# A change to a kernel

A Trainium2 kernel in Tile for eight cores. Each change is traced through the code before it is run; then its result is given, and at the end why.

## The inputs

From the reference program:

~~~python
kernel_name = 'mk_decoder_postln_d1_seqx_r8_105677'
~~~

The reference program's inputs, by name, type and shape, before any split over the cores:

~~~text
x: bfloat16 [32, 128, 128]
ctx_1024: bfloat16 [32, 128, 128]
L0_attn_wq: bfloat16 [16, 128, 8]
L0_attn_bq: bfloat16 [16, 1, 8]
L0_attn_wk: bfloat16 [16, 128, 8]
L0_attn_bk: bfloat16 [16, 1, 8]
L0_attn_wv: bfloat16 [16, 128, 8]
L0_attn_bv: bfloat16 [16, 1, 8]
L0_attn_wo: bfloat16 [128, 128]
L0_attn_bo: bfloat16 [128]
L0_xattn_Wk: bfloat16 [8, 8]
L0_xattn_Wq: bfloat16 [8, 8]
L0_xattn_Wv: bfloat16 [8, 8]
L0_xattn_Wo: bfloat16 [128, 128]
L0_ffn_W1: bfloat16 [512, 128]
L0_ffn_b1: bfloat16 [512]
L0_ffn_W2: bfloat16 [128, 512]
L0_ffn_b2: bfloat16 [128]
~~~

## The kernel

This version passes the check below.

~~~python
import numpy as np
import ml_dtypes
from concourse import mybir
import concourse.bass as bass
from concourse.libnrt import PhysicalAddress, get_dma_mask_from_physical, logical_to_physical_core_id
BF = mybir.dt.bfloat16
F32 = mybir.dt.float32
F16 = mybir.dt.float16
ACT = mybir.ActivationFunctionType
ALU = mybir.AluOpType
AX = mybir.AxisListType
SQ8 = float(1.0 / np.sqrt(8.0))
EPS = 1e-5
def input_shard_spec():
    s = ("core_a", "core_b", "hbm")
    return {"x": (s, None, None), "ctx_1024": (s, None, None)}
def _consts():
    p = np.arange(128)
    ident = np.eye(128, dtype=np.float32)
    blk = ((p[:, None] // 8) == (p[None, :] // 8)).astype(np.float32)
    mask4 = (((p[:, None] // 8) % 4) == np.arange(4)[None, :]).astype(np.float32)
    cb = np.concatenate([ident, blk], axis=1).astype(ml_dtypes.bfloat16)
    cf = np.concatenate([ident, mask4], axis=1).astype(np.float32)
    return cb, cf
def kernel(tc, ins, outs):
    nc = tc.nc
    x, ctx = ins["x"], ins["ctx_1024"]
    out = outs[0]
    cb_np, cf_np = _consts()
    cb_d = nc.inline_tensor(cb_np, name="cb_tab")
    cf_d = nc.inline_tensor(cf_np, name="cf_tab")
    from contextlib import ExitStack
    es = ExitStack()
    cst = es.enter_context(tc.sbuf_pool(name="cst", bufs=1))
    wk2 = es.enter_context(tc.sbuf_pool(name="wk2", bufs=2))
    wk4 = es.enter_context(tc.sbuf_pool(name="wk4", bufs=4))
    ps_s = es.enter_context(tc.psum_pool(name="ps_s", bufs=2))
    ps_m = es.enter_context(tc.psum_pool(name="ps_m", bufs=1))
    def T(shape, dt, name):
        return cst.tile(shape, dt, name=name)
    x_sb = T([128, 4, 128], BF, "x_sb")
    ctx_sb = T([128, 4, 128], BF, "ctx_sb")
    blk_sb = T([128, 128], BF, "blk_sb")
    idf_sb = T([128, 128], F32, "idf_sb")
    mask4 = T([128, 4], F32, "mask4")
    wq_sb = T([128, 16, 8], BF, "wq_sb")
    wk_sb = T([128, 16, 8], BF, "wk_sb")
    w16 = T([16, 2, 128, 8], BF, "w16")
    wv_sb = T([128, 16, 8], BF, "wv_sb")
    bv_sb = T([128, 128], BF, "bv_sb")
    wo_sb = T([128, 128], BF, "wo_sb")
    xwo_sb = T([128, 128], BF, "xwo_sb")
    xw8 = T([8, 3, 8], BF, "xw8")
    w1_sb = T([128, 4, 128], BF, "w1_sb")
    b1_sb = T([128, 4], BF, "b1_sb")
    w2_sb = T([128, 512], BF, "w2_sb")
    b2_sb = T([128, 128], BF, "b2_sb")
    rows = T([128, 3, 128], BF, "rows")
    E0 = T([128, 512], BF, "E0")
    idb_t = T([128, 128], BF, "idb")
    idb = idb_t[:]
    idf = idf_sb[:]
    blk = blk_sb[:]
    PE_, ACT_, DVE_, POOL_, SP_ = (mybir.EngineType.PE, mybir.EngineType.Activation, mybir.EngineType.DVE,
                                   mybir.EngineType.Pool, mybir.EngineType.SP)
    def psb(shape, dt, name):
        return ps_s.tile(shape, dt, name=name, tag="s")
    M = [ps_m.tile([128, 512], F32, name=f"M{i}") for i in range(4)]
    def bfv(i, lo, n):
        return M[i][:, lo:lo + n // 2].bitcast(BF)
    ms = tc.manual_schedule(engines={PE_, ACT_, DVE_})
    ms.__enter__()
    ms2 = tc.manual_schedule(engines={POOL_, SP_})
    ms2.__enter__()
    nc.vector.memset(rows[:], 0.0)
    xr = x[:, :, :].rearrange("b t d -> t b d")
    nc.sync.dma_start(x_sb[:, 0:1, :], xr[:, 0:1, :])
    nc.sync.dma_start(w16[:, 0], ins["L0_attn_wq"][:, :, :])
    nc.sync.dma_start(w16[:, 1], ins["L0_attn_wk"][:, :, :])
    for i, nm in enumerate(("L0_attn_bq", "L0_attn_bk")):
        nc.sync.dma_start(rows[0:1, i, :], ins[nm][:, :, :].rearrange("h o e -> o (h e)"))
    nc.sync.dma_start(x_sb[:, 1:4, :], xr[:, 1:4, :])
    nc.sync.dma_start(wv_sb[:], ins["L0_attn_wv"][:, :, :].rearrange("h d e -> d h e"))
    nc.sync.dma_start(bv_sb[:], ins["L0_attn_bv"][:, :, :].rearrange("h o e -> (h o e)").partition_broadcast(128))
    nc.sync.dma_start(wo_sb[:], ins["L0_attn_wo"][:, :])
    nc.sync.dma_start(rows[0:1, 2, :], ins["L0_attn_bo"][:].unsqueeze(0))
    nc.sync.dma_start(xw8[:, 0, :], ins["L0_xattn_Wk"][:, :])
    nc.sync.dma_start(xw8[:, 1, :], ins["L0_xattn_Wq"][:, :])
    nc.sync.dma_start(xw8[:, 2, :], ins["L0_xattn_Wv"][:, :])
    nc.sync.dma_start(ctx_sb[:], ctx[:, :, :].rearrange("b t d -> t b d"))
    nc.sync.dma_start(blk_sb[:], cb_d[:, 128:256])
    nc.sync.dma_start(xwo_sb[:], ins["L0_xattn_Wo"][:, :])
    nc.sync.dma_start(w1_sb[:], ins["L0_ffn_W1"][:, :].rearrange("(c p) d -> p c d", p=128))
    nc.sync.dma_start(w2_sb[:], ins["L0_ffn_W2"][:, :])
    nc.sync.dma_start(idf_sb[:], cf_d[:, 0:128])
    nc.sync.dma_start(b1_sb[:], ins["L0_ffn_b1"][:].rearrange("(c p) -> p c", p=128))
    nc.sync.dma_start(b2_sb[:], ins["L0_ffn_b2"][:].partition_broadcast(128))
    warm = T([128, 1], F32, "warm")
    nc.vector.memset(warm[:], 0.0)
    nc.vector.memset(E0[:], 0.0)
    nc.vector.memset(E0[0:1, 0:384], 1.0)
    wdump = T([128, 1], F32, "wdump")
    nc.scalar.activation(wdump[:], warm[:], ACT.Exp)
    nc.gpsimd.memset(idb, 0.0)
    nc.gpsimd.affine_select(out=idb, in_=idb, compare_op=ALU.not_equal, fill=1.0, base=0,
                            pattern=[[-1, 128]], channel_multiplier=1)
    nhalf = T([128, 4], F32, "nhalf")
    nc.gpsimd.memset(nhalf[:], -0.5)
    eps4 = T([128, 4], F32, "eps4")
    nc.gpsimd.memset(eps4[:], EPS)
    V9 = T([128, 4, 16, 9], BF, "V9")
    C9 = T([128, 4, 16, 9], BF, "C9")
    nc.gpsimd.memset(V9[:, :, :, 8:9], 1.0)
    nc.gpsimd.memset(C9[:, :, :, 8:9], 1.0)
    ally = [T([128, 8, 256], BF, f"ally{j}") for j in range(2)]
    r127 = T([2, 128], F32, "r127")
    nc.gpsimd.memset(r127[:], 1.0 / 127.0)
    neg = T([128, 512], F16, "neg")
    nc.gpsimd.memset(neg[:], -1536.0)
    c1536 = T([128, 1], F32, "c1536")
    nc.gpsimd.memset(c1536[:], 1536.0)
    c0255 = T([128, 2], F32, "c0255")
    nc.gpsimd.memset(c0255[:, 0:1], 0.0)
    nc.gpsimd.memset(c0255[:, 1:2], 255.0)
    wq2 = wq_sb[:].rearrange("p h e -> p (h e)")
    wk2_ = wk_sb[:].rearrange("p h e -> p (h e)")
    wv2 = wv_sb[:].rearrange("p h e -> p (h e)")
    xT = T([128, 512], BF, "xT")
    Qm = T([128, 4, 512], BF, "Qm")
    QT = T([128, 256], BF, "QT")
    KT = T([128, 512], BF, "KT")
    woT = T([128, 128], BF, "woT")
    uwq = M[0][:, 0:64].bitcast(BF).rearrange("p (e h) -> p e h", e=8)
    uwk = M[1][:, 0:64].bitcast(BF).rearrange("p (e h) -> p e h", e=8)
    def filler(t, n, w=512):
        for _ in range(n):
            nc.tensor.matmul(t[:, 0:w], E0[:, 384:512], E0[:, 0:w], start=True, stop=True)
    filler(M[3], 2)
    b0 = slice(0, 128)
    b1 = slice(128, 256)
    b13 = slice(128, 512)
    nc.tensor.transpose(bfv(2, 0, 128), x_sb[:, 0, :], idb)
    for i, uw in enumerate((uwq, uwk)):
        for e in range(8):
            nc.tensor.transpose(uw[:, e, :], w16[:, i, :, e], idb[0:16, 0:16])
    ua = M[2][:, 128:256]
    ub = M[0][:, 128:256]
    nc.vector.tensor_reduce(mask4[:], idb.rearrange("p (g j e) -> p j g e", g=4, j=4), AX.XY, ALU.add)
    nc.vector.tensor_copy(xT[:, b0], bfv(2, 0, 128))
    nc.vector.tensor_copy(wq_sb[:], uwq.rearrange("d e h -> d h e"))
    nc.scalar.activation(wk_sb[:], uwk.rearrange("d e h -> d h e"), ACT.Copy)
    nc.tensor.matmul(ua, wq2, xT[:, b0], start=True, stop=False)
    nc.tensor.matmul(ua, rows[:, 0, :], E0[:, b0], start=False, stop=True)
    nc.tensor.matmul(ub, wk2_, xT[:, b0], start=True, stop=False)
    nc.tensor.matmul(ub, rows[:, 1, :], E0[:, b0], start=False, stop=True)
    def qmask(o, src):
        nc.vector.tensor_tensor(o, src.unsqueeze(1).to_broadcast([128, 4, 128]),
                                mask4[:].unsqueeze(2).to_broadcast([128, 4, 128]), ALU.mult)
    qmask(Qm[:, :, b0], ua)
    nc.scalar.activation(KT[:, b0], ub, ACT.Copy)
    for b in range(1, 4):
        nc.tensor.transpose(bfv(3, 0, 384)[:, 128 * (b - 1):128 * b], x_sb[:, b, :], idb)
    nc.scalar.activation(xT[:, b13], bfv(3, 0, 384), ACT.Copy)
    KKm = T([128, 4, 512], BF, "KKm")
    x1 = T([128, 4, 128], BF, "x1")
    x1T = T([128, 4, 128], BF, "x1T")
    x2 = T([128, 4, 128], F32, "x2")
    stat = T([128, 2, 3], F32, "stat")
    wo2T = T([128, 128], BF, "wo2T")
    PT, units, On, OT, Ysb, rd, mv, rs = {}, {}, {}, {}, {}, {}, {}, {}
    def S(k):
        n, u = k // 2, k % 2
        t = units[k] = psb([128, 2, 4, 128], F32, "sc")
        bs = slice(128 * (n % 4), 128 * (n % 4) + 128)
        if n < 4:
            for g in (2 * u, 2 * u + 1):
                r = slice(32 * g, 32 * g + 32)
                nc.tensor.matmul(t[:, g % 2], KT[r, bs], Qm[r, :, bs], start=True, stop=True, tile_position=(32 * g, 0))
        else:
            for j in range(4):
                for g in (2 * u, 2 * u + 1):
                    r = slice(32 * g, 32 * g + 32)
                    nc.tensor.matmul(t[:, g % 2, j, :], KKm[r, j, bs], x1T[r, n - 4, :], start=True, stop=True,
                                     tile_position=(32 * g, 0))
    def Ex(k):
        n, u = k // 2, k % 2
        PT[n, u] = wk4.tile([128, 8, 128], BF, name="PT", tag="PT")
        nc.scalar.activation(PT[n, u][:].rearrange("p h q -> p (h q)"),
                             units[k][:].rearrange("p a h q -> p (a h q)"), ACT.Exp, scale=SQ8)
    def AV(n, u):
        Vn = V9 if n < 4 else C9
        for h in range(8 * u, 8 * u + 8):
            nc.tensor.matmul(M[n % 2][:, 9 * h:9 * h + 9], PT[n, u][:, h % 8, :], Vn[:, n % 4, h, :],
                             start=True, stop=True)
    def O(n):
        return M[n % 2][:, 0:144].rearrange("p (h e) -> p h e", e=9)
    rdall = T([128, 8, 16], F32, "rdall")
    def recip(n):
        nc.vector.reciprocal(rdall[:, n, :], O(n)[:, :, 8])
    def omul(n):
        On[n] = wk2.tile([128, 16, 8], BF, name="On", tag="On")
        nc.vector.tensor_tensor(On[n][:], O(n)[:, :, 0:8], rdall[:, n, :].unsqueeze(2).to_broadcast([128, 16, 8]), ALU.mult)
    def OTt(n):
        nc.tensor.transpose(bfv(2 + n % 2, 320, 128), On[n][:].rearrange("p h e -> p (h e)"), idb)
    def OTc(n):
        OT[n] = wk2.tile([128, 128], BF, name="OT", tag="OT")
        nc.vector.tensor_copy(OT[n][:], bfv(2 + n % 2, 320, 128))
    def Yp(n):
        return M[2 + n % 2][:, 0:128]
    def WO(n):
        Y = Yp(n)
        if n < 4:
            nc.tensor.matmul(Y, E0[:, 0:128], rows[:, 2, :], start=True, stop=False)
            nc.tensor.matmul(Y, xT[:, 128 * n:128 * n + 128], idb, start=False, stop=False)
            nc.tensor.matmul(Y, OT[n][:], woT[:], start=False, stop=True)
        elif n < 7:
            nc.tensor.matmul(Y, OT[n][:], wo2T[:], start=True, stop=True)
        else:
            nc.tensor.matmul(Y, x1T[:, n - 4, :], idb, start=True, stop=False)
            nc.tensor.matmul(Y, OT[n][:], wo2T[:], start=False, stop=True)
    Yv = {}
    def yadd(n):
        if n < 4 or n == 7:
            Yv[n] = Yp(n)
        else:
            Ysb[n] = wk2.tile([128, 128], F32, name="Ysb", tag="Ysb")
            nc.vector.tensor_tensor(Ysb[n][:], Yp(n), x1[:, n - 4, :], ALU.add)
            Yv[n] = Ysb[n][:]
    sts, ves, mms = {}, {}, {}
    def bns(n):
        sts[n] = wk2.tile([128, 6], F32, name="st", tag="st")
        nc.vector.bn_stats(sts[n][:], Yv[n])
    def bna(n):
        mv[n] = wk2.tile([128, 2], F32, name="mv", tag="mv")
        nc.vector.bn_aggr(mv[n][:], sts[n][:])
    ve_t = {}
    def vep_v(n):
        ve_t[n] = wk2.tile([128, 1], F32, name="ve", tag="ve")
        nc.vector.tensor_scalar(ve_t[n][:], mv[n][:, 1:2], EPS, None, ALU.add)
    def vep_p(n):
        rs[n] = wk2.tile([128, 1], F32, name="rs", tag="rs")
        nc.gpsimd.tensor_tensor(rs[n][:], ve_t[n][:], nhalf[:, 0:1], ALU.pow)
    def lnorm(n):
        if n < 4:
            nc.vector.tensor_scalar(x1[:, n, :], Yv[n], mv[n][:, 0:1], rs[n][:, 0:1], ALU.subtract, ALU.mult)
        else:
            eng = nc.gpsimd if n < 7 else nc.vector
            eng.tensor_scalar(x2[:, n - 4, :], Yv[n], mv[n][:, 0:1], rs[n][:, 0:1], ALU.subtract, ALU.mult)
    def mmx(n):
        mms[n] = wk2.tile([128, 2], F32, name="mm", tag="mm")
        nc.vector.tensor_reduce(mms[n][:, 0:1], Yv[n], AX.X, ALU.max)
        nc.vector.tensor_reduce(mms[n][:, 1:2], Yv[n], AX.X, ALU.min)
    def stt(n):
        nc.vector.tensor_scalar(stat[:, :, 2], mms[n][:], mv[n][:, 0:1], rs[n][:, 0:1], ALU.subtract, ALU.mult)
    def xTt(n):
        nc.tensor.transpose(bfv(2 + n % 2, 256, 128), x1[:, n, :], idb)
    def xTc(n):
        nc.vector.tensor_copy(x1T[:, n, :], bfv(2 + n % 2, 256, 128))
    def qk(w, o, i, lo, hi):
        nc.tensor.matmul(o, w, xT[:, lo:hi], start=True, stop=False)
        nc.tensor.matmul(o, rows[:, i, :], E0[:, 0:hi - lo], start=False, stop=True)
    def q_side():
        nc.vector.tensor_copy(QT[:], M[2][:, 0:256])
    def q_mask(b):
        for j in range(4):
            o, i_ = Qm[:, j, 128 * b:128 * b + 128], QT[:, 128 * b - 256:128 * b - 128]
            if b == 2 and j >= 2:
                nc.vector.tensor_scalar(o, i_, mask4[:, j:j + 1], None, ALU.mult)
            else:
                nc.gpsimd.tensor_scalar(o, i_, mask4[:, j:j + 1], 0.0, ALU.mult, ALU.add)
    def v_side_pe():
        for b in range(4):
            nc.tensor.matmul(M[1][:, 128 * b:128 * b + 128], xT[:, 128 * b:128 * b + 128], wv2, start=True, stop=True)
    def v_side():
        nc.vector.tensor_tensor(V9[:, :, :, 0:8], M[1][:].rearrange("p (b h e) -> p b h e", b=4, e=8),
                                bv_sb[:].rearrange("p (h e) -> p h e", e=8).unsqueeze(1).to_broadcast([128, 4, 16, 8]),
                                ALU.add)
    def wo_side():
        nc.tensor.transpose(bfv(0, 0, 128), wo_sb[:], idb)
        nc.vector.tensor_copy(woT[:], bfv(0, 0, 128))
    cT = T([128, 512], BF, "cT")
    w8 = T([8, 3, 16, 8], BF, "w8")
    id8 = T([8, 16, 8], BF, "id8")
    BDM2 = T([128, 2, 128], BF, "BDM2")
    BDM, BDv = BDM2[:, 0, :], BDM2[:, 1, :]
    KKT = T([128, 512], BF, "KKT")
    xwoT = T([128, 128], BF, "xwoT")
    r2 = lambda ap: ap.rearrange("p h e -> p (h e)")
    bc = lambda ap, n: ap.unsqueeze(1).to_broadcast([8, n, 8])
    def c_side_pool():
        nc.gpsimd.tensor_copy(id8[:], bc(idb[0:8, 0:8], 16))
        for i in range(3):
            nc.gpsimd.tensor_copy(w8[:, i], bc(xw8[:, i, :], 16))
    def c9_pool():
        for b in range(4):
            nc.gpsimd.tensor_copy(C9[:, b, :, 0:8], ctx_sb[:, b, :].rearrange("p (h e) -> p h e", e=8))
    def c_side():
        cub = bfv(3, 0, 512)
        for b in range(4):
            nc.tensor.transpose(cub[:, 128 * b:128 * b + 128], ctx_sb[:, b, :], idb)
        nc.tensor.matmul(M[3][:, 256:384], r2(w8[:, 0]), r2(w8[:, 1]), start=True, stop=True)
        nc.tensor.matmul(M[3][:, 384:512], r2(id8[:]), r2(w8[:, 2]), start=True, stop=True)
        nc.vector.tensor_tensor(BDM2[:], M[3][:, 256:512].rearrange("p (i c) -> p i c", i=2),
                                blk.unsqueeze(1).to_broadcast([128, 2, 128]), ALU.mult)
        nc.vector.tensor_copy(cT[:], cub)
    def KK():
        nc.tensor.matmul(M[1][:], BDM, cT[:], start=True, stop=True)
    def KKc():
        nc.vector.tensor_copy(KKT[:], M[1][:])
    def KKmask(eng, c, j):
        if eng is nc.vector:
            eng.tensor_scalar(KKm[:, j, c], KKT[:, c], mask4[:, j:j + 1], None, ALU.mult)
        else:
            eng.tensor_scalar(KKm[:, j, c], KKT[:, c], mask4[:, j:j + 1], 0.0, ALU.mult, ALU.add)
    def xwo_1():
        nc.tensor.transpose(bfv(3, 384, 128), xwo_sb[:], idb)
        nc.vector.tensor_copy(xwoT[:], bfv(3, 384, 128))
    def xwo_2():
        nc.tensor.matmul(M[3][:, 128:256], BDv, xwoT[:], start=True, stop=True)
        nc.vector.tensor_copy(wo2T[:], M[3][:, 128:256])
    wm = T([128, 2], F32, "wm")
    wmm = T([2, 1], F32, "wmm")
    wmd = T([2, 2], F32, "wmd")
    sw = T([128, 2], F32, "sw")
    isw = T([128, 2], F32, "isw")
    b1f = T([128, 4], F32, "b1f")
    wsrc = (w1_sb[:].rearrange("p c d -> p (c d)"), w2_sb[:])
    wqa = [T([128, 512], F16, f"wqa{i}") for i in range(2)]
    wqT = [T([128, 4, 128], BF, f"wqT{i}") for i in range(2)]
    wm4 = T([128, 2, 4], F32, "wm4")
    def wq_max(i, k):
        nc.vector.tensor_reduce(wm4[:, i, k:k + 1], wsrc[i][:, 128 * k:128 * k + 128], AX.X, ALU.max,
                                apply_absolute_value=True)
    idf2 = T([128, 2, 128], F32, "idf2")
    def idf2_pool():
        for i in range(2):
            nc.gpsimd.tensor_scalar(idf2[:, i, :], idf, (1.0 - 2.0 * i) / 255.0, 0.0, ALU.mult, ALU.add)
    def b1cast():
        nc.vector.tensor_copy(b1f[:], b1_sb[:])
    nc.gpsimd.tensor_copy(id8[:], bc(idb[0:8, 0:8], 16))
    lo_h, hi_h, all_h = slice(0, 256), slice(256, 512), slice(0, 512)
    tasks = {}
    def task(name, eng, dur, fn, deps=(), rd=(), wr=()):
        tasks[name] = (eng, dur, fn, tuple(deps), tuple(rd), tuple(wr))
    V, P, A, E = "V", "P", "A", "E"
    def pev(name, dpe, fpe, dv, fv, bank, deps=(), vdeps=(), eng=V):
        task(name, E, dpe, fpe, deps, wr=[bank])
        task(name + "c", eng, dv, fv, [name, *vdeps], rd=[bank])
    pev("k1", .22, lambda: qk(wk2_, M[1][:, 128:256], 1, 128, 256),
        .2, lambda: nc.vector.tensor_copy(KT[:, b1], M[1][:, 128:256]), "M1")
    pev("q1", .22, lambda: qk(wq2, M[0][:, 256:384], 0, 128, 256),
        .6, lambda: qmask(Qm[:, :, b1], M[0][:, 256:384]), "M0")
    pev("k23", .5, lambda: qk(wk2_, M[3][:, 0:256], 1, 256, 512),
        .33, lambda: nc.vector.tensor_copy(KT[:, 256:512], M[3][:, 0:256]), "M3")
    pev("q23", .5, lambda: qk(wq2, M[2][:, 0:256], 0, 256, 512), .33, q_side, "M2")
    pev("v", .45, v_side_pe, .6, v_side, "M1", deps=["k1c"])
    pev("wo", .11, lambda: nc.tensor.transpose(bfv(0, 0, 128), wo_sb[:], idb),
        .13, lambda: nc.vector.tensor_copy(woT[:], bfv(0, 0, 128)), "M0", deps=["q1c"])
    def qm(b, j):
        o, i_ = Qm[:, j, 128 * b:128 * b + 128], QT[:, 128 * b - 256:128 * b - 128]
        if b == 2 and j >= 2:
            nc.vector.tensor_scalar(o, i_, mask4[:, j:j + 1], None, ALU.mult)
        else:
            nc.gpsimd.tensor_scalar(o, i_, mask4[:, j:j + 1], 0.0, ALU.mult, ALU.add)
    for b in (2, 3):
        for j in range(4):
            dv = b == 2 and j >= 2
            task(f"qm{b}{j}", V if dv else P, .16 if dv else .34, lambda b=b, j=j: qm(b, j), ["q23c"])
    for i in range(3):
        task(f"w8{i}", P, .23, lambda i=i: nc.gpsimd.tensor_copy(w8[:, i], bc(xw8[:, i, :], 16)), [f"dma{i}"])
        task(f"dma{i}", "D", 1.2 + .4 * i, lambda: None)
    task("dmac", "D1", 3.6, lambda: None)
    task("dmaw", "D2", 4.5, lambda: None)
    cub = bfv(3, 0, 512)
    def ctxT():
        for b in range(4):
            nc.tensor.transpose(cub[:, 128 * b:128 * b + 128], ctx_sb[:, b, :], idb)
    def BDpe():
        nc.tensor.matmul(M[3][:, 256:384], r2(w8[:, 0]), r2(w8[:, 1]), start=True, stop=True)
        nc.tensor.matmul(M[3][:, 384:512], r2(id8[:]), r2(w8[:, 2]), start=True, stop=True)
    pev("ctx", .43, ctxT, .33, lambda: nc.vector.tensor_copy(cT[:], cub), "M3", deps=["k23c", "dmac"])
    pev("BD", .3, BDpe, .34, lambda: nc.vector.tensor_tensor(
        BDM2[:], M[3][:, 256:512].rearrange("p (i c) -> p i c", i=2),
        blk.unsqueeze(1).to_broadcast([128, 2, 128]), ALU.mult), "M3", deps=["k23c", "w80", "w81", "w82", "dmac"])
    pev("KK", .43, KK, .6, KKc, "M1", deps=["vc", "ctxc", "BDc"])
    for j in (2, 3):
        task(f"Km{j}", V, .26, lambda j=j: KKmask(nc.vector, slice(0, 512), j), ["KKc"])
    for h_ in range(2):
        for j in (0, 1):
            task(f"Km{j}{h_}", P, .45, lambda j=j, h_=h_: KKmask(nc.gpsimd, slice(256 * h_, 256 * h_ + 256), j), ["KKc"])
    for b in range(4):
        task(f"c9{b}", P, .23, lambda b=b: nc.gpsimd.tensor_copy(
            C9[:, b, :, 0:8], ctx_sb[:, b, :].rearrange("p (h e) -> p h e", e=8)), ["dmac"])
    pev("xw1", .11, lambda: nc.tensor.transpose(bfv(3, 384, 128), xwo_sb[:], idb),
        .13, lambda: nc.vector.tensor_copy(xwoT[:], bfv(3, 384, 128)), "M3", deps=["BDc", "ctxc", "dmaw"])
    pev("xw2", .11, lambda: nc.tensor.matmul(M[3][:, 128:256], BDv, xwoT[:], start=True, stop=True),
        .2, lambda: nc.vector.tensor_copy(wo2T[:], M[3][:, 128:256]), "M3", deps=["xw1c"])
    for i in range(2):
        for k in range(4):
            task(f"wm{i}{k}", V, .2, lambda i=i, k=k: wq_max(i, k), ["wm_rel"])
    task("wm_rel", "D3", 7.0, lambda: None)
    task("b1c", V, .07, b1cast, ["wm_rel"])
    for i in range(2):
        task(f"idf2{i}", P, .26, lambda i=i: nc.gpsimd.tensor_scalar(
            idf2[:, i, :], idf, (1.0 - 2.0 * i) / 255.0, 0.0, ALU.mult, ALU.add), ["wm_rel"])
        for k in range(4):
            task(f"ally{i}{k}", P, .22, lambda i=i, k=k: nc.gpsimd.memset(
                ally[i][:, 2 * k:2 * k + 2, :].bitcast(F32), 0.0), ["idf2" + str(i)])
    for k in range(16):
        n = k // 2
        if n == 0:
            d = []
        elif n == 1:
            d = ["k1c", "q1c"]
        elif n < 4:
            d = ["k23c"] + [f"qm{n}{j}" for j in range(4)]
        else:
            d = [f"xT{n - 4}c", "Km2", "Km3", f"Km0{(n - 4) // 2}", f"Km1{(n - 4) // 2}"]
        if k >= 2:
            d.append(f"Ex{k - 2}")
        if k:
            d.append(f"S{k - 1}")
        task(f"S{k}", E, .47, lambda k=k: S(k), d)
        d = [f"S{k}"] + ([f"Ex{k - 1}"] if k else [])
        if k >= 4:
            d.append(f"AV{k - 4}")
        task(f"Ex{k}", A, .904, lambda k=k: Ex(k), d)
    for n in range(8):
        bo, by = f"M{n % 2}", f"M{2 + n % 2}"
        early = {0: ["woc", "q1c", "vc"], 1: ["KKc", "vc"]}.get(n, [f"on{n - 2}"])
        if n >= 4:
            early = early + [f"c9{n - 4}"]
        for u in range(2):
            task(f"AV{2 * n + u}", E, .22, lambda n=n, u=u: AV(n, u), [f"Ex{2 * n + u}", "vc", *early], wr=[bo])
        task(f"rc{n}", V, .17, lambda n=n: recip(n), [f"AV{2 * n}", f"AV{2 * n + 1}"], rd=[bo])
        task(f"on{n}", V, .2, lambda n=n: omul(n), [f"rc{n}"] + ([f"OT{n - 2}"] if n > 1 else []), rd=[bo])
        early = {0: ["q23c"], 1: ["BDc", "ctxc"]}.get(n, [f"OT{n - 2}c"])
        if n > 1:
            early = early + [f"WO{n - 2}"]
        pev(f"OT{n}", .11, lambda n=n: OTt(n), .13, lambda n=n: OTc(n), by, deps=[f"on{n}", *early])
        d = [f"OT{n}c", "woc"] + ([f"lN{n - 2}" if n - 2 < 4 else f"ya{n - 2}"] if n > 1 else ["q23c"])
        if n >= 4:
            d += ["xw2c", f"xT{n - 4}c"]
        task(f"WO{n}", E, .32 if n < 4 else .11, lambda n=n: WO(n), d, wr=[by])
        y = f"WO{n}"
        two = [f"lN{n - 2}"] if n > 1 else []
        if 4 <= n < 7:
            task(f"ya{n}", V, .2, lambda n=n: yadd(n), [y, *two], rd=[by])
            y = f"ya{n}"
        task(f"bs{n}", V, .2, lambda n=n: (None if 4 <= n < 7 else yadd(n), bns(n)), [y, *two], rd=[] if 4 <= n < 7 else [by])
        task(f"ba{n}", V, .08, lambda n=n: bna(n), [f"bs{n}", *two])
        task(f"ve{n}", V, .07, lambda n=n: vep_v(n), [f"ba{n}", *two])
        task(f"pw{n}", P, .51, lambda n=n: vep_p(n), [f"ve{n}", *two])
        if n < 4:
            task(f"lN{n}", V, .32, lambda n=n: lnorm(n), [f"pw{n}"], rd=[by])
            pev(f"xT{n}", .11, lambda n=n: xTt(n), .13, lambda n=n: xTc(n), by, deps=[f"lN{n}"])
        elif n < 7:
            task(f"lN{n}", P, .76, lambda n=n: lnorm(n), [f"pw{n}"])
    x2T = []
    def x2T_alloc():
        x2T.append(psb([128, 2, 512], F32, "x2T_ps"))
    def xps(b):
        return x2T[0][:, b, :]
    def wT_ps():
        return xps(1).bitcast(BF).rearrange("p (i c d) -> p i c d", i=2, c=4)
    def mmr(i, lo, hi, m):
        nc.vector.tensor_reduce(stat[:, m, i:i + 1], xps(0)[:, lo:hi], AX.X, (ALU.max, ALU.min)[m])
    def x2t(b):
        nc.tensor.transpose(xps(0)[:, 128 * b:128 * b + 128], x2[:, b, :], idf)
    def wraw(i):
        if not x2T:
            x2T_alloc()
        src = (w1_sb[:].rearrange("p c d -> p (c d)"), w2_sb[:])[i]
        for c in range(4):
            nc.tensor.transpose(wT_ps()[:, i, c, :], src[:, 128 * c:128 * c + 128], idb)
    def wq_a(i):
        nc.scalar.activation(wqa[i][:], wT_ps()[:, i].rearrange("p c d -> p (c d)"), ACT.Identity, bias=c1536[:, 0:1],
                             scale=isw[:, i:i + 1])
    def wq_b(i):
        nc.vector.tensor_scalar(wqa[i][:], wqa[i][:], 1536.0 + 127.0, 1536.0 - 127.0, ALU.min, ALU.max)
    def wq_c(i):
        nc.vector.tensor_scalar(wqT[i][:].rearrange("p c d -> p (c d)"), wqa[i][:], -1536.0, None, ALU.add)
    gd = T([128, 1], F32, "gd")
    task("gelu", A, 1.4, lambda: nc.scalar.activation(gd[:], warm[:], ACT.Gelu), ["Ex15"])
    task("wr0", E, .43, lambda: wraw(0), ["S15", "Ex14", "wm_rel"], wr=["X1"])
    task("wr1", E, .43, lambda: wraw(1), ["wr0"], wr=["X1"])
    task("wmr", V, .07, lambda: nc.vector.tensor_reduce(wm[:], wm4[:], AX.X, ALU.max),
         [f"wm{i}{k}" for i in range(2) for k in range(4)])
    pev("ws1", .21, lambda: nc.tensor.transpose(xps(0)[0:2, 0:128], wm[:], idf),
        .2, lambda: nc.vector.tensor_reduce(wmm[:], xps(0)[0:2, 0:128], AX.X, ALU.max), "X0", deps=["wmr", "wr0"])
    task("wmd", V, .13, lambda: nc.vector.tensor_scalar(wmd[:], idf[0:2, 0:2], wmm[:, 0:1], None, ALU.mult), ["ws1c"])
    pev("ws2", .42, lambda: nc.tensor.matmul(xps(0)[:, 128:130], r127[:], wmd[:], start=True, stop=True),
        .07, lambda: nc.vector.tensor_scalar(sw[:], xps(0)[:, 128:130], 1e-8, None, ALU.max), "X0", deps=["wmd"])
    task("isw", V, .08, lambda: nc.vector.reciprocal(isw[:], sw[:]), ["ws2c"])
    task("wa0", A, .66, lambda: wq_a(0), ["isw", "gelu"], rd=["X1"])
    task("wa1", A, .66, lambda: wq_a(1), ["wa0", "wr1"], rd=["X1"])
    for b in range(3):
        task(f"x2t{b}", E, .21, lambda b=b: x2t(b), [f"lN{b + 4}", "ws2c", "wr0"], wr=["X0"])
    for m in range(2):
        task(f"mmr{m}", V, .33, lambda m=m: mmr(0, 0, 256, m), ["x2t0", "x2t1"], rd=["X0"])
        task(f"mms{m}", V, .2, lambda m=m: mmr(1, 256, 384, m), ["x2t2"], rd=["X0"])
    task("mmx", V, .4, lambda: mmx(7), ["bs7"], rd=["M3"])
    task("stt", V, .19, lambda: stt(7), ["mmx", "pw7", "mms0", "mms1", "mmr0", "mmr1"])
    task("wb0", V, .2, lambda: wq_b(0), ["wa0"])
    task("wc0", V, .2, lambda: wq_c(0), ["wb0"])
    succ = {t: [] for t in tasks}
    for t, v in tasks.items():
        for d in v[3]:
            succ[d].append(t)
    prio = {}
    def bl(t):
        if t not in prio:
            prio[t] = tasks[t][1] + max([bl(q) + (.19 if tasks[q][0] != tasks[t][0] else .05) for q in succ[t]], default=0.0)
        return prio[t]
    for t in tasks:
        bl(t)
    end, free, order = {}, {}, []
    lastw, lastr = {}, {}
    todo = dict(tasks)
    while todo:
        best = None
        cand = {}
        for t, (eng, dur, fn, deps, rd_, wr_) in todo.items():
            if any(d not in end for d in deps):
                continue
            est = free.get(eng, 0.0)
            for d in deps:
                de = tasks[d][0]
                est = max(est, end[d] + (.19 if de != eng else (.06 if eng == V else 0.0)))
            for b in rd_:
                for e2, f2 in lastw.get(b, {}).items():
                    if e2 != eng:
                        est = max(est, f2 + .19)
            for b in wr_:
                for e2, f2 in lastr.get(b, {}).items():
                    if e2 != eng:
                        est = max(est, f2 + .19)
            cand.setdefault(eng, []).append((est, t))
        for eng, c in cand.items():
            m = min(c)[0]
            e_, t_ = min(((e, t) for e, t in c if e <= m + .12), key=lambda q: -prio[q[1]])
            if best is None or e_ < best[0]:
                best = (e_, t_)
        e_, t_ = best
        eng, dur, fn, deps, rd_, wr_ = todo.pop(t_)
        end[t_] = free[eng] = e_ + dur
        for b in rd_:
            lastr.setdefault(b, {})[eng] = e_ + dur
        for b in wr_:
            lastw.setdefault(b, {})[eng] = e_ + dur
        order.append(t_)
    for t_ in order:
        tasks[t_][2]()
    x2T_ps = x2T[0]
    w1T, w2T = wqT
    hps = [None] * 4
    hus = psb([128, 2, 512], F32, "h_ps")
    def hneg(c):
        hps[c] = hus[:, c, :] if c < 2 else M[2 * (c - 2)][:]
        nc.tensor.matmul(hps[c], w1T[:, c, :], neg[:], start=True, stop=False)
    filler(hus[:, 0, :], 3)
    ms2.__exit__(None, None, None)
    def xsend(mine, k):
        n = mine.shape[2]
        every = T([128, 8, 2 * n], F32, f"gevery{k}")
        with tc.collective(replica_groups=[list(range(8))], shared_outs=[every[:]], sems=1) as cc:
            inc = cc.remote_dma_broadcast_einops(every[:], mine.rearrange("p i j -> p (i j)"), remote_sem=cc.sems[0],
                                                 repeat="R p f -> S p R f")
            cc.wait_inc(cc.sems[0], inc, acquire=[every[:]])
        return every
    def scal1(every, k):
        er = T([128, 2], F32, f"er{k}")
        ev = every[:].rearrange("p r (i j) -> p i r j", i=2)
        nc.vector.tensor_reduce(er[:, 0:1], ev[:, 0], AX.XY, ALU.max)
        nc.vector.tensor_reduce(er[:, 1:2], ev[:, 1], AX.XY, ALU.min)
        g_ps = M[1][:, 0:256].rearrange("p (i q) -> p i q", i=2)
        for i in range(2):
            nc.tensor.matmul(g_ps[:, i, :], er[:, i:i + 1].to_broadcast([128, 128]), idf2[:, i, :], start=True, stop=True)
        g = T([128, 2], F32, f"g{k}")
        nc.vector.tensor_reduce(g[:], g_ps, AX.X, ALU.max)
        s = T([128, 1], F32, f"s{k}")
        nc.vector.tensor_scalar(s[:], g[:, 0:1], g[:, 1:2], 1e-8, ALU.add, ALU.max)
        inv = T([128, 1], F32, f"inv{k}")
        nc.vector.reciprocal(inv[:], s[:])
        return g, s, inv
    def scal_z(g, inv, k):
        z = T([128, 1], F32, f"z{k}")
        nc.vector.tensor_scalar(z[:], g[:, 1:2], inv[:, 0:1], -255.0, ALU.mult, ALU.mult)
        return z
    def scal_l(z, k):
        l16 = T([128, 1], F16, f"l16{k}")
        nc.vector.tensor_scalar(l16[:], z[:], -255.0, 1536.0, ALU.max, ALU.add)
        return l16
    def scal_lo(l16, k):
        lo = T([128, 2], F32, f"lo{k}")
        nc.vector.scalar_tensor_tensor(lo[:], l16[:].to_broadcast([128, 2]), 1536.0, c0255[:], ALU.min, ALU.add)
        return lo
    def scal3(s, k):
        sx = T([128, 1], F32, f"sx{k}")
        nc.vector.tensor_scalar(sx[:], s[:], sw[:, k:k + 1], None, ALU.mult)
        return sx
    every1 = xsend(stat[:], 0)
    lnorm(7)
    x2t(3)
    xs = T([128, 4, 4, 32], F32, "xs")
    xsf = xs[:].rearrange("p t b q -> p (t b q)")
    nc.scalar.activation(xs[:].rearrange("p t b q -> p b q t"),
                         x2T_ps[:, 0, :].rearrange("p (b q t) -> p b q t", b=4, t=4), ACT.Copy)
    hneg(0)
    hneg(1)
    wq_b(1)
    wq_c(1)
    g, s_, inv = scal1(every1, 0)
    hneg(2)
    hneg(3)
    filler(M[1], 1)
    xa = T([128, 512], F16, "xa")
    xq = T([128, 512], F16, "xq")
    nc.scalar.activation(xa[:, 256:512], xsf[:, 256:512], ACT.Identity, bias=c1536[:, 0:1], scale=inv[:, 0:1])
    z = scal_z(g, inv, 0)
    nc.vector.tensor_scalar(xa[:, 0:256], xsf[:, 0:256], inv[:, 0:1], 1536.0, ALU.mult, ALU.add)
    l16 = scal_l(z, 0)
    sx = scal3(s_, 0)
    lo = scal_lo(l16, 0)
    for i in range(2):
        nc.vector.tensor_scalar(xq[:, 256 * i:256 * i + 256], xa[:, 256 * i:256 * i + 256], lo[:, 0:1], lo[:, 1:2], ALU.max, ALU.min)
    h = T([128, 4, 512], BF, "h")
    junk = T([128, 8, 512], BF, "junk")
    hm = T([128, 2, 4], F32, "hm")
    for c in range(4):
        nc.tensor.matmul(hps[c], w1T[:, c, :], xq[:], start=False, stop=True)
    for c in range(4):
        nc.scalar.activation(h[:, c, :], hps[c], ACT.Gelu, bias=b1f[:, c:c + 1], scale=sx[:, 0:1])
        nc.vector.tensor_scalar(junk[:, 2 * c, :], h[:, c, :], 1.0, -3e38, ALU.mult, ALU.max, accum_out=hm[:, 0, c:c + 1])
        nc.vector.tensor_scalar(junk[:, 2 * c + 1, :], h[:, c, :], 1.0, 3e38, ALU.mult, ALU.min, accum_out=hm[:, 1, c:c + 1])
    gs = T([128, 1], F32, "gs")
    nc.scalar.activation(gs[:], c1536[:], ACT.Sqrt)
    xpo = psb([128, 2, 512], F32, "xp_ps")
    xp_ps = xpo[:, 0, :].rearrange("p (t d) -> p t d", t=4)
    for t in range(4):
        nc.tensor.transpose(xp_ps[:, t, :], xsf[:, 128 * t:128 * t + 128], idf)
    ops = [M[3][:, 0:256].rearrange("p (i d) -> p i d", i=2), xpo[:, 1, 0:256].rearrange("p (i d) -> p i d", i=2)]
    def o_neg(j):
        for c in range(4):
            nc.tensor.matmul(ops[j], neg[:, 0:128], w2T[:, c, :].unsqueeze(1).to_broadcast([128, 2, 128]),
                             start=(c == 0), stop=False)
    o_neg(0)
    filler(M[1], 2)
    every2 = xsend(hm[:], 1)
    x2b = T([128, 4, 128], F32, "x2b")
    nc.vector.tensor_tensor(x2b[:], xp_ps, b2_sb[:].unsqueeze(1).to_broadcast([128, 4, 128]), ALU.add)
    o_neg(1)
    filler(M[1], 1)
    g, s_, inv = scal1(every2, 1)
    ha = T([128, 4, 512], F16, "ha")
    hq = T([128, 4, 512], F16, "hq")
    for p_ in range(2):
        nc.scalar.activation(ha[:, 2 * p_:2 * p_ + 2, 256:512], h[:, 2 * p_:2 * p_ + 2, 256:512], ACT.Identity,
                             bias=c1536[:, 0:1], scale=inv[:, 0:1])
    z = scal_z(g, inv, 1)
    nc.vector.tensor_scalar(ha[:, 0:2, 0:256], h[:, 0:2, 0:256], inv[:, 0:1], 1536.0, ALU.mult, ALU.add)
    l16 = scal_l(z, 1)
    nc.vector.tensor_scalar(ha[:, 2:4, 0:256], h[:, 2:4, 0:256], inv[:, 0:1], 1536.0, ALU.mult, ALU.add)
    lo = scal_lo(l16, 1)
    sx = scal3(s_, 1)
    y = [T([128, 2, 128], BF, f"y{j}") for j in range(2)]
    for j in range(2):
        cs = slice(256 * j, 256 * j + 256)
        if j == 0:
            nc.vector.tensor_scalar(hq[:, :, cs], ha[:, :, cs], lo[:, 0:1], lo[:, 1:2], ALU.max, ALU.min)
        else:
            for p_ in range(2):
                nc.vector.tensor_scalar(hq[:, 2 * p_:2 * p_ + 2, cs], ha[:, 2 * p_:2 * p_ + 2, cs], lo[:, 0:1], lo[:, 1:2],
                                        ALU.max, ALU.min)
        for i in range(2):
            t = 2 * j + i
            for c in range(4):
                nc.tensor.matmul(ops[j][:, i, :], hq[:, c, 128 * t:128 * t + 128], w2T[:, c, :], start=False, stop=(c == 3 and i == 1))
    eps1 = eps4[:, 0:1]
    pre = T([128, 4, 128], F32, "pre")
    mv3 = T([128, 4, 2], F32, "mv3")
    sd3 = T([128, 4], F32, "sd3")
    rs3 = T([128, 4], F32, "rs3")
    nb3 = T([128, 4], F32, "nb3")
    st3 = [wk4.tile([128, 6], F32, name="st3", tag="st3") for _ in range(4)]
    def ln3_pre(j):
        for t in (2 * j, 2 * j + 1):
            nc.vector.scalar_tensor_tensor(pre[:, t, :], ops[j][:, t % 2, :], sx[:, 0:1], x2b[:, t, :], ALU.mult, ALU.add)
    def ln3_st(j):
        for t in (2 * j, 2 * j + 1):
            nc.vector.bn_stats(st3[t][:], pre[:, t, :])
        for t in (2 * j, 2 * j + 1):
            nc.vector.bn_aggr(mv3[:, t, :], st3[t][:])
        nc.scalar.activation(sd3[:, 2 * j:2 * j + 2], mv3[:, 2 * j:2 * j + 2, 1], ACT.Sqrt, bias=eps1)
    def ln3_y(j):
        p = slice(2 * j, 2 * j + 2)
        nc.vector.reciprocal(rs3[:, p], sd3[:, p])
        nc.vector.scalar_tensor_tensor(nb3[:, p], mv3[:, p, 0], -1.0, rs3[:, p], ALU.mult, ALU.mult)
        t = 2 * j
        nc.vector.tensor_scalar(y[j][:, 0, :], pre[:, t, :], mv3[:, t, 0:1], rs3[:, t:t + 1], ALU.subtract, ALU.mult)
        t += 1
        nc.scalar.activation(y[j][:, 1, :], pre[:, t, :], ACT.Identity, bias=nb3[:, t:t + 1], scale=rs3[:, t:t + 1])
    ln3_pre(0)
    ln3_st(0)
    ln3_pre(1)
    ln3_y(0)
    ln3_st(1)
    ln3_y(1)
    orr = out[:, :, :].rearrange("(r b) q d -> r (b q d)", r=8).rearrange("r (p t d) -> p r (t d)", p=128, t=4)
    with tc.collective(replica_groups=[list(range(8))], shared_outs=[a[:] for a in ally], sems=2) as cc:
        for j in range(2):
            for arm in tc.SwitchCoreId([POOL_], n=128):
                r = arm.logical % 8
                phys = [logical_to_physical_core_id(arm.logical - r + i, 0) for i in range(8)]
                root = PhysicalAddress.from_phys(phys[0])
                masks = [get_dma_mask_from_physical(p, phys[0]) for p in phys]
                if r == 0:
                    if j == 0:
                        cc.wait_entry_barrier(synchronizes=[a[:] for a in ally])
                    cc.wait_inc(cc.sems[j], sum(m.bit_count() for m in masks[1:]), acquire=[ally[j][:]])
                else:
                    cc.remote_dma(ally[j][:, r, :], y[j][:].rearrange("p i d -> p (i d)"), remote_sem=cc.sems[j],
                                  pid=root.pnc, routing_id=root.rid, dma_engine_mask=masks[r])
    with tc.manual_schedule(engines={SP_}):
        for j in range(2):
            nc.sync.dma_start(orr[:, 0, 256 * j:256 * j + 256], y[j][:].rearrange("p i d -> p (i d)"))
            nc.sync.dma_start(orr[:, 1:8, 256 * j:256 * j + 256], ally[j][:, 1:8, :])
    ms.__exit__(None, None, None)
    es.close()
~~~

## The check

Each version is built for the chip and then run in the instruction-level simulator with its race detector on. The run must end, and the outputs must be finite and agree with the reference within bounds. A version can fail by a data race, a semaphore race, a deadlock, NaN or inf, wrong values, a read of memory that it has not written, or a refusal by the build. The simulator fills memory that was never written with NaN and refuses most reads of bytes that still belong to an earlier tile. Tile gives a tile its slot at its first write; tiles of one tag take their slots in the order in which the code first writes them, while other ready work may be reordered; a deadlock over slots is found when the kernel is built. The race detector takes semaphore waits and drains, with what follows from them, as order. Queue order serves between TensorE's matmuls and transposes, except in the row-tile case below; on another engine it does not order a compute instruction's write after an earlier compute instruction's read, whatever the distance. It also counts as data races, when nothing orders them, two engines on one PSUM bank and 32-partition quadrant, reads included; two matmuls from different row tiles of one tiling mode into one bank and quadrant; and two Pool instructions in which different Q7 cores both read or both write the same 16 partitions, the cores being counted from each operand's start partition. A wait on an engine's compute instruction covers its earlier compute instructions. Most reads of SBUF or PSUM bytes last written under another tensor's name are refused, padding included.

## Change 1, to the kernel above

~~~diff
--- before.py
+++ after.py
@@ -172,16 +172,17 @@
         n, u = k // 2, k % 2
         t = units[k] = psb([128, 2, 4, 128], F32, "sc")
         bs = slice(128 * (n % 4), 128 * (n % 4) + 128)
-        if n < 4:
-            for g in (2 * u, 2 * u + 1):
-                r = slice(32 * g, 32 * g + 32)
-                nc.tensor.matmul(t[:, g % 2], KT[r, bs], Qm[r, :, bs], start=True, stop=True, tile_position=(32 * g, 0))
-        else:
-            for j in range(4):
-                for g in (2 * u, 2 * u + 1):
+        for g in range(4):
+            r = slice(32 * g, 32 * g + 32)
+            if n < 4:
+                nc.tensor.matmul(t[:, g % 2, 2 * (g // 2):2 * (g // 2) + 2, :], KT[r, bs], Qm[r, 2 * u:2 * u + 2, bs],
+                                 start=True, stop=True, tile_position=(32 * g, 0))
+        if n >= 4:
+            for j in range(2):
+                for g in range(4):
                     r = slice(32 * g, 32 * g + 32)
-                    nc.tensor.matmul(t[:, g % 2, j, :], KKm[r, j, bs], x1T[r, n - 4, :], start=True, stop=True,
-                                     tile_position=(32 * g, 0))
+                    nc.tensor.matmul(t[:, g % 2, 2 * (g // 2) + j, :], KKm[r, 2 * u + j, bs], x1T[r, n - 4, :],
+                                     start=True, stop=True, tile_position=(32 * g, 0))
     def Ex(k):
         n, u = k // 2, k % 2
         PT[n, u] = wk4.tile([128, 8, 128], BF, name="PT", tag="PT")
@@ -189,9 +190,11 @@
                              units[k][:].rearrange("p a h q -> p (a h q)"), ACT.Exp, scale=SQ8)
     def AV(n, u):
         Vn = V9 if n < 4 else C9
-        for h in range(8 * u, 8 * u + 8):
-            nc.tensor.matmul(M[n % 2][:, 9 * h:9 * h + 9], PT[n, u][:, h % 8, :], Vn[:, n % 4, h, :],
-                             start=True, stop=True)
+        for g in range(4):
+            for j in range(2):
+                h = 4 * g + 2 * u + j
+                nc.tensor.matmul(M[n % 2][:, 9 * h:9 * h + 9], PT[n, u][:, 4 * (g % 2) + 2 * (g // 2) + j, :],
+                                 Vn[:, n % 4, h, :], start=True, stop=True)
     def O(n):
         return M[n % 2][:, 0:144].rearrange("p (h e) -> p h e", e=9)
     rdall = T([128, 8, 16], F32, "rdall")
@@ -420,7 +423,7 @@
             d.append(f"Ex{k - 2}")
         if k:
             d.append(f"S{k - 1}")
-        task(f"S{k}", E, .47, lambda k=k: S(k), d)
+        task(f"S{k}", E, .32, lambda k=k: S(k), d)
         d = [f"S{k}"] + ([f"Ex{k - 1}"] if k else [])
         if k >= 4:
             d.append(f"AV{k - 4}")
~~~

### Trace

1. Hunks in order.
 - Hunk 1, `S(k)`: every unit now uses all four row groups g = 0..3. Previously it used only 2u and 2u+1. The free index of `t` becomes `2 * (g // 2)` (+ j), and the head index of `Qm`/`KKm` becomes `2 * u` (+ j). It touches the PSUM tag "s", with tile `[128, 2, 4, 128]` F32.
 - Hunk 2, `AV(n, u)`: the head order and the `PT` index are remapped. It touches M0/M1 columns 0..143, `PT`, `V9` and `C9`.
 - Hunk 3: the cost of `S{k}` in the hand scheduler goes from .47 to .32. It touches only the emission order.

2. Does the new head mapping agree between writer and reader? `mask4` keeps rows with `(p // 8) % 4 == j`, so row group g with mask j is head 4g + j.
 - In `S`, for k = 0 (n = 0, u = 0), g = 2 writes `t[:, 0, 2:4, :]` from `Qm[64:96, 0:2, 0:128]`, which is heads 8 and 9. Flattened by `"p a h q -> p (a h q)"`, they are slots 0·4 + 2 and 3.
 - `AV(0, 0)` with g = 2, j = 0 gives h = 8 and `PT` index 4·0 + 2·1 + 0 = 2. These agree.
 - For k = 1 (u = 1), g = 3, j = 1 gives h = 12 + 2 + 1 = 15 and `PT` index 4 + 2 + 1 = 7. `S` put `Qm[96:128, 2:4]` at `t[:, 1, 2:4]`, and its second entry is flat 7. These agree.
 - For n ≥ 4, `KKm[r, 2 * u + j]` goes to `t[:, g % 2, 2 * (g // 2) + j, :]`, which is the same map.
 Both units together cover heads 0..15 once each, so `O(n)` is complete. The values would be right.

3. Are shapes and operands legal? The moving operand `Qm[r, 2u:2u+2, bs]` is 32 × 2 × 128, which is 256 columns. The output `t[:, g % 2, a:a+2, :]` is 128 × 256 fp32, or 1 KiB, inside one 2 KiB bank. Operands start at partition 32g, matching `tile_position=(32 * g, 0)`. Nothing here is out of bounds.

4. Are the inputs written before use? For n = 1, `Qm` block 1 comes from `q1c`. For n = 2 and 3 the dependencies name all `qm{n}{j}`. For n ≥ 4, `Km2`, `Km3`, `Km0…` and `Km1…` are all named. For n = 0 the prologue `qmask(Qm[:, :, b0], ua)` writes all four j. Using all four g only widens the partitions read, and those writers cover 128 partitions. This closes.

5. Which PSUM banks does one `S` fill, and from which row tiles? `t` holds 2 × 4 × 128 × 4 = 4096 bytes per partition, so index 0 of its second dimension is one bank and index 1 the next.
 - Before, with u = 0: bank 0 took only g = 0 and bank 1 only g = 1. With u = 1: bank 0 took g = 2 and bank 1 took g = 3. Each bank had one row tile per use.
 - After, for k = 0: g = 0 writes bank 0 columns 0..255 from row tile (0, 0); g = 1 writes bank 1 columns 0..255 from (32, 0); g = 2 writes bank 0 columns 256..511 from (64, 0); g = 3 writes bank 1 columns 256..511 from (96, 0).
 So g = 0 and g = 2 share bank 0, and g = 1 and g = 3 share bank 1, each on all 128 output partitions and therefore all four quadrants.

6. Does anything order g = 0 against g = 2? The four matmuls are emitted back to back in one Python loop, on one engine, with no other engine's result between them. The only neighbour between g = 0 and g = 2 is g = 1, another row tile. The columns are disjoint, but the Trainium skill's PSUM page states that different row tiles cannot access the same bank at the same time and that software must synchronise them. It measured collision errors on trn2 for exactly this case, with wrong sums for very narrow matmuls. Column disjointness therefore gives no shelter. Tile gives two TensorE instructions queue order only, which does not serve across row tiles. The check counts two matmuls from different row tiles of one mode into one bank and quadrant as a data race. All four have the same mode: K = 32 rows, M = 128 columns. No line closes this question.

7. The n ≥ 4 branch, k = 8: for j = 0, g = 0 writes `t[:, 0, 0]` and g = 2 writes `t[:, 0, 2]`; for j = 1 they write `t[:, 0, 1]` and `t[:, 0, 3]`. That is again row tiles (0, 0) and (64, 0) in bank 0 without a wait. At k = 15 the pattern is unchanged. The conflict appears in all sixteen units, first in `S0`.

8. Could `start=True` from g = 2 harm g = 0's result? It clears the bits of the bank and not the data, and no matmul accumulates into `t`. The values survive this.

9. AV: its matmuls use K = 128, the full array, writing 9 columns per head, each with `start=True, stop=True` and none accumulating. The order h = 0, 1, 4, 5, … changes nothing here. `recip` and `omul` still depend on both AV tasks.

10. Hunk 3: the emission order still respects every `deps` list. `S{k}` follows `Ex{k-2}` and `S{k-1}`, and `Ex{k}` follows `AV{k-4}`, so the two "s" slots and four `PT` slots are still cycled in order. A cycle of waits does not appear.

11. Weighing: the arithmetic is consistent and the dependencies hold. The one fault is the pairing of row tiles 0/64 and 32/96 in a bank, which is present on every schedule and met in the first score unit. A PSUM data race is the forecast, well ahead of wrong values.

Verdict before the run: it fails with a data race (chance of passing: 4 in 100).

### Result

The version failed with a data race.

~~~text
concourse.bass_interp.WorkerRaceCondition: Worker process crashed during simulation: 1 (exit code 1), 2 (exit code 1), 3 (exit code 1), 5 (exit code 1), 6 (exit code 1), 7 (exit code 1), 8 (exit code 1)
Worker 1 raised bass_rust.PsumBankConflict: PSUM bank conflict (core 0): PE WRITE(sc_253) and the earlier PE WRITE(sc_253) both use PSUM bank 0, partitions 0-31, and nothing orders them: the earlier instruction is PE instruction #54 and engine PE is only synchronized with PE instructions through #46. PSUM collision: two Tensor Engine matmuls from different row tiles (stationary operands at SBUF partitions 0 and 64, tiling mode 32x128) write the same PSUM bank quadrant (partitions 0-127 and 0-127) without ordering. The PE array runs different row tiles of one tiling mode concurrently; on trn2 t [cut]
Prior Instruction I-254 :  PE Matmult wait:S[DVE_88]>=8 out=[dt.float32@sc_253_set:[[1024, 128], [1, 256]]] in=[dt.bfloat16@Qm_189_set:[[2048, 32], [512, 2], [1, 128]], dt.bfloat16@KT_191_set:[[512, 32], [1, 128]]] start_tensor_calc=True stop_tensor_calc=True tile_size=(32, 128) tile_position=(0, 0) ldweights=False  layer=timed_kernel
Current Instruction I-256 :  PE Matmult out=[dt.float32@sc_253_set+256:[[1024, 128], [1, 256]]] in=[dt.bfloat16@Qm_189_set+131072:[[2048, 32], [512, 2], [1, 128]], dt.bfloat16@KT_191_set+32768:[[512, 32], [1, 128]]] start_tensor_calc=True stop_tensor_calc=True tile_size=(32, 128) tile_position=(64, 0) ldweights=False  layer=timed_kernel
Prior Instruction Traceback:
File "kernel.py", line 556, in kernel
tasks[t_][2]()
File "kernel.py", line 426, in <lambda>
task(f"S{k}", E, .32, lambda k=k: S(k), d)
File "kernel.py", line 178, in S
nc.tensor.matmul(t[:, g % 2, 2 * (g // 2):2 * (g // 2) + 2, :], KT[r, bs], Qm[r, 2 * u:2 * u + 2, bs],
~~~

## Trying a fix

Steps 5 and 6 of the trace found this fault: earlier I-254 (#54, `S0`, g = 0, row tile 0) and current I-256 (g = 2, row tile 64, output offset 256) share bank 0 of `sc_253`; PE is synchronized only through #46. The message is cut after "on trn2 t".

~~~diff
--- before.py
+++ after.py
@@ -171,10 +171,11 @@
     def S(k):
         n, u = k // 2, k % 2
-        t = units[k] = psb([128, 2, 4, 128], F32, "sc")
+        if u == 0:
+            units[n] = [psb([128, 2, 4, 128], F32, "sc") for _ in range(2)]
         bs = slice(128 * (n % 4), 128 * (n % 4) + 128)
         for g in range(4):
             r = slice(32 * g, 32 * g + 32)
             if n < 4:
-                nc.tensor.matmul(t[:, g % 2, 2 * (g // 2):2 * (g // 2) + 2, :], KT[r, bs], Qm[r, 2 * u:2 * u + 2, bs],
+                nc.tensor.matmul(units[n][g // 2][:, g % 2, 2 * u:2 * u + 2, :], KT[r, bs], Qm[r, 2 * u:2 * u + 2, bs],
                                  start=True, stop=True, tile_position=(32 * g, 0))
         if n >= 4:
@@ -182,11 +183,12 @@
                 for g in range(4):
                     r = slice(32 * g, 32 * g + 32)
-                    nc.tensor.matmul(t[:, g % 2, 2 * (g // 2) + j, :], KKm[r, 2 * u + j, bs], x1T[r, n - 4, :],
+                    nc.tensor.matmul(units[n][g // 2][:, g % 2, 2 * u + j, :], KKm[r, 2 * u + j, bs], x1T[r, n - 4, :],
                                      start=True, stop=True, tile_position=(32 * g, 0))
     def Ex(k):
         n, u = k // 2, k % 2
         PT[n, u] = wk4.tile([128, 8, 128], BF, name="PT", tag="PT")
-        nc.scalar.activation(PT[n, u][:].rearrange("p h q -> p (h q)"),
-                             units[k][:].rearrange("p a h q -> p (a h q)"), ACT.Exp, scale=SQ8)
+        for i in range(2):
+            nc.scalar.activation(PT[n, u][:, 4 * i:4 * i + 4, :].rearrange("p (a j) q -> p a (j q)", a=2),
+                                 units[n][i][:, :, 2 * u:2 * u + 2, :].rearrange("p a j q -> p a (j q)"), ACT.Exp, scale=SQ8)
     def AV(n, u):
         Vn = V9 if n < 4 else C9
@@ -194,5 +196,5 @@
             for j in range(2):
                 h = 4 * g + 2 * u + j
-                nc.tensor.matmul(M[n % 2][:, 9 * h:9 * h + 9], PT[n, u][:, 4 * (g % 2) + 2 * (g // 2) + j, :],
+                nc.tensor.matmul(M[n % 2][:, 9 * h:9 * h + 9], PT[n, u][:, 2 * g + j, :],
                                  Vn[:, n % 4, h, :], start=True, stop=True)
     def O(n):
@@ -421,5 +423,5 @@
             d = [f"xT{n - 4}c", "Km2", "Km3", f"Km0{(n - 4) // 2}", f"Km1{(n - 4) // 2}"]
         if k >= 2:
-            d.append(f"Ex{k - 2}")
+            d.append(f"Ex{k - 1 - k % 2}")
         if k:
             d.append(f"S{k - 1}")
@@ -486,5 +488,5 @@
     gd = T([128, 1], F32, "gd")
     task("gelu", A, 1.4, lambda: nc.scalar.activation(gd[:], warm[:], ACT.Gelu), ["Ex15"])
-    task("wr0", E, .43, lambda: wraw(0), ["S15", "Ex14", "wm_rel"], wr=["X1"])
+    task("wr0", E, .43, lambda: wraw(0), ["S15", "Ex15", "wm_rel"], wr=["X1"])
     task("wr1", E, .43, lambda: wraw(1), ["wr0"], wr=["X1"])
     task("wmr", V, .07, lambda: nc.vector.tensor_reduce(wm[:], wm4[:], AX.X, ALU.max),
~~~

Two tiles per `n` give each `g` its own bank, so no two row tiles share one while the tiles live; later users wait for their exponentials. Tag "s" keeps two slots and four banks. Both tiles now live until the odd `Ex`, which even `S` and `wr0` therefore name. `PT` holds head 4g + 2u + j at 2g + j. Remaining risks are the reordered emission and the bank order between `Ex` and the next `S`. Chance of passing: 86 in 100.

The patched version passed the check.

The pass confirms the values and the waits in the simulator; the patched version was not run on a chip. The patch cures the fault: within one `n` each row group keeps its own bank, and all four stay in every unit. It gives up overlap: `Ex` of a unit and `S` of the next share banks within one `n`, and the next `n` waits for the odd `Ex`. The dependency changes were not tested alone.

## Why change 1 failed

The rule that decides the case is in the message and in the Trainium skill's PSUM page: different row tiles of one tiling mode may not write one bank and quadrant unordered, and disjoint columns do not help.

Before the change, `for g in (2 * u, 2 * u + 1):` gave a unit two row tiles, and `g % 2` gave each its own bank.

A chip would be harmed too: the PSUM page reports error 1004 measured for such TensorE pairs at four or more fp32 columns, and these write 256 in the n < 4 branch.

The trace in hindsight. The forecast of a data race was right, and steps 5 and 6 decided it. The traceback points to the n < 4 matmul, as step 7's "first in `S0`" requires. The pair g = 1 and g = 3 is likely the same fault, but the run stopped before naming it.

The first run was stopped in simulation, so the kernel was built; this agrees with step 10, since a deadlock over slots is found at the build. That run settled neither the values nor the n >= 4 branch of step 7. The patched version ran both branches to the end with right values, under a new bank layout and a new `PT` index. It keeps the head split 4g + 2u + j of step 2, which the pass supports. It says nothing of the old layout's index into `PT`, which rests on step 2's arithmetic.

To carry over. When a change regroups row-tiled matmuls, list for each PSUM bank and quadrant the row tiles that write it between two orderings; more than one row tile of one tiling mode there is a race, even at disjoint columns.
